# A change to a kernel

A Trainium2 kernel in raw Bass. Each change is traced through the code before it is run; then its result is given, and at the end why.

## The kernel

This version passes the check below. Parts that the changes do not touch are left out, as marked.

~~~python
import math
from contextlib import ExitStack, contextmanager
import numpy as np
import concourse.bass as bass
from concourse import mybir
F32, F32R, BF16 = mybir.dt.float32, mybir.dt.float32r, mybir.dt.bfloat16
U32, I32 = mybir.dt.uint32, mybir.dt.int32
ALU, ACT, AX = mybir.AluOpType, mybir.ActivationFunctionType, mybir.AxisListType
P = 128
B, T, D = 32, 256, 256
S = 77
H, DH = 16, 16
G, HG = 2, 8
NC, NK = T // P, D // P
# ... lines 15 to 22 left out
TOK = B * T
PAIRS = B // 2
# ... lines 25 to 28 left out
ROW = D + 1
EPS = 1e-5
LINE = T + S - 1
# ... lines 32 to 39 left out
def constants():
# ... lines 41 to 49 left out
    before = p[:, None] < p[None, :]
    k = np.arange(LINE)
    hot = np.zeros((32, LINE))
    hot[buckets(S - 1 - k), k] = 1
    a = 2 * np.pi * (np.outer(np.arange(D), np.arange(D)) % D) / D
    f = np.float32
    return {
        "c_ident": ident.astype(f), "c_head_of_dim": head_of_dim.astype(f), "c_head_of_rest": head_of_rest.astype(f),
        "c_expand": expand.reshape(H, -1).astype(f), "c_before": before.astype(f), "c_hot": hot.astype(f),
# ... lines 59 to 62 left out
def build(nc, a, out):
# ... lines 64 to 71 left out
    with keep:
        sems = {}
        def sem(name):
            if name not in sems:
                sems[name] = keep.enter_context(nc.semaphore(name))
            return sems[name]
# ... lines 78 to 82 left out
        token_id = sbuf(keep, "token_id", [P, NC])
        gates = sbuf(keep, "gates", [P, 4])
        first_row = sbuf(keep, "first_row", [P, E])
        tile_table = sbuf(keep, "tile_table", [1, 2 * NT], I32)
        sb1 = lambda name, shape, dt=F32: sbuf(part1, name, shape, dt)
        w_hi = sb1("w_hi", [P, 9, NK, D], F32R)
        w_lo = sb1("w_lo", [P, 9, NK, D], F32R)
        wg_hi = sb1("wg_hi", [P, NK, E], F32R)
        wg_lo = sb1("wg_lo", [P, NK, E], F32R)
        wg_raw = sb1("wg_raw", [P, NK, E])
        head_of_dim = sb1("head_of_dim", [P, HG])
        head_of_rest = sb1("head_of_rest", [P, HG])
        expand = sb1("expand", [H, G, KEYS], F32R)
        ident_b = sb1("ident_b", [P, P], BF16)
        ident_r = sb1("ident_r", [P, P], F32R)
        before_b = sb1("before_b", [P, P], BF16)
        ones_b = sb1("ones_b", [P, P], BF16)
        iota_e = sb1("iota_e", [P, E])
        bq = sb1("bq", [P, G])
        bk = sb1("bk", [P, 2, G])
        bv_row = sb1("bv_row", [P, D])
        bo_row = sb1("bo_row", [P, D])
# ... lines 105 to 110 stand in the diff
        bias_t = sb1("bias_t", [P, NC, G, KEYS], BF16)
        x = [sb1(f"x{u}", [P, NC, D]) for u in range(2)]
        xn = [sb1(f"xn{u}", [P, NC, D]) for u in range(2)]
        x_end = sb1("x_end", [P, NC, D])
        xr = sb1("xr", [P, NC, D])
        stats = [sb1(f"stats{u}", [P, NC, 6]) for u in range(2)]
        mv = [sb1(f"mv{u}", [P, NC, 2]) for u in range(2)]
        var = [sb1(f"var{u}", [P, NC]) for u in range(2)]
        rstd = [sb1(f"rstd{u}", [P, NC]) for u in range(2)]
        t_hi = [sb1(f"t_hi{u}", [P, NK, T], F32R) for u in range(2)]
        t_lo = [sb1(f"t_lo{u}", [P, NK, T], F32R) for u in range(2)]
        q_hi = [sb1(f"q_hi{u}", [P, G, T], F32R) for u in range(2)]
        q_lo = [sb1(f"q_lo{u}", [P, G, T], F32R) for u in range(2)]
        ctx = [sb1(f"ctx{u}", [P, NK, S]) for u in range(2)]
        c_hi = sb1("c_hi", [P, NK, 2, 2 * S0 + REST], F32R)
        c_lo = sb1("c_lo", [P, NK, 2, 2 * S0 + REST], F32R)
        SP = S + 1
        k_hi = sb1("k_hi", [P, 2, G, 2, SP], F32R)
        k_lo = sb1("k_lo", [P, 2, G, 2, SP], F32R)
        kb_hi = sb1("kb_hi", [P, 2, 2, G, KEYS], F32R)
        kb_lo = sb1("kb_lo", [P, 2, 2, G, KEYS], F32R)
# ... lines 132 to 136 left out
        neg_mx = [sb1(f"neg_mx{u}", [H, T], F32R) for u in range(2)]
        pr = [sb1(f"pr{u}", [P, G, NJ, T]) for u in range(2)]
        pr_rest = [sb1(f"pr_rest{u}", [REST, G, T]) for u in range(2)]
# ... lines 140 to 142 left out
        score = sb1("score", [P, NC, E])
# ... lines 144 to 147 left out
        hot = sb1("hot", [P, 2, NC, E])
        hot_s = sb1("hot_s", [P, 2, NC, E])
        weight = [sb1(f"weight{u}", [P, 2, NC]) for u in range(2)]
# ... lines 151 to 155 left out
        routed = [sb1(f"routed{u}", [P, 2, NC, ROW]) for u in range(2)]
# ... lines 157 to 169 left out
        wf_gate = sb1("wf_gate", [P, 1])
        half_act = sb1("half_act", [P, 1])
        half_dve = sb1("half_dve", [P, 1])
        fft_in = pr[0][:].rearrange("p g j t -> p (g j t)").rearrange("p (n k d) -> p n k d", n=4, k=NK)
        w_raw = {w: pr[1][:].rearrange("p g j t -> p (g j t)").rearrange("p (n k d) -> p n k d", n=4, k=NK)[:, n]
                 for n, w in enumerate((WQ0, WK0, WO0, WV0))}
        w_raw |= {w: t[:] for w, t in ((WQ1, x[0]), (WK1, x[1]), (WO1, xn[0]), (WV1, xn[1]))}
        WEIGHTS = ((WQ0, "wq0_t"), (WK0, "wk0_t"), (WO0, "wo0_t"), (WV0, "wv0_t"),
                   (WQ1, "L1_xattn_wq"), (WK1, "L1_xattn_wk"), (WO1, "L1_xattn_wo"), (WV1, "L1_xattn_wv"))
        rflat = [r[:].rearrange("p j c d -> p (j c d)") for r in routed]
        fft_neg, fft_ut = (rflat[0][:, n * 512:(n + 1) * 512].rearrange("p (k d) -> p k d", k=NK) for n in range(2))
        fft_vt, wf_full = (rflat[1][:, n * 512:(n + 1) * 512].rearrange("p (k d) -> p k d", k=NK) for n in range(2))
        before_f = x_end[:, 0, 0:P]
        bias_f = pr[0][:].rearrange("p g j t -> p (g j) t")
        bias_rest_f = pr_rest[0][:]
        bias_t_f = pr[1][:].rearrange("p g j t -> p (g j t)").rearrange("p (c g h s) -> p c g h s", c=NC, g=G, h=HG)
        vflat = vb[:].rearrange("p l u n -> p (l u n)")
        expand_raw = vflat[0:H, 0:G * KEYS].rearrange("p (g n) -> p g n", g=G)
        hot_raw = vflat[0:32, 1280:1280 + LINE]
        line_sb = vflat[0:H, 2600:2600 + LINE]
        bias_t_rest_f = vflat[:, 2048:2048 + NC * G * REST].rearrange("p (c g h s) -> p c g h s", c=NC, g=G, h=HG)
# ... lines 191 to 197 stand in the diff
            return bass.AP(t, part0 * row + offset, [[row, parts], *dims])
        sb2 = lambda name, shape, dt=F32: sbuf(part2, name, shape, dt)
        part1.close()
        up_hi = sb2("up_hi", [P, E, NK * HID], F32R)
        up_lo = sb2("up_lo", [P, E, NK * HID], F32R)
        down_hi = sb2("down_hi", [P, E, NH * D], F32R)
        down_lo = sb2("down_lo", [P, E, NH * D], F32R)
        raw = [sb2(f"raw{i}", [P, 1024]) for i in range(4)]
        xe = [sb2(f"xe{i}", [P, ROW]) for i in range(DEEP)]
        ids = [sb2(f"ids{i}", [P, 1], U32) for i in range(DEEP)]
        xt_hi = [sb2(f"xt_hi{i}", [P, NK, P], F32R) for i in range(2)]
        xt_lo = [sb2(f"xt_lo{i}", [P, NK, P], F32R) for i in range(2)]
        relu = [sb2(f"relu{i}", [P, HID]) for i in range(2)]
        h = [sb2(f"h{i}", [P, HID]) for i in range(2)]
        ht_hi = [sb2(f"ht_hi{i}", [P, NH, P], F32R) for i in range(2)]
        ht_lo = [sb2(f"ht_lo{i}", [P, NH, P], F32R) for i in range(2)]
        y = [sb2(f"y{i}", [P, D]) for i in range(DEEP)]
        def passes(hi_a, lo_a, hi_b, lo_b):
            return ((hi_a, hi_b), (lo_a, hi_b), (hi_a, lo_b))
        def cols(t, l, u, g, tile):
            return t[:, l, u, g, tile * P:tile * P + (P if tile < NJ else REST)]
        def carrier(engine):
            engine.sem_inc(sem("carried"), 1)
        def num(t, per, more):
            return t[0] * per + (t[1] * per + more)
        def wait(engine, name, value):
            if not isinstance(value, int) or value > 0:
                engine.wait_ge(sem(name), value)
        def half(do, a, early, slots):
            def fill(slot):
                for stage, *args in slots.get(slot, ()):
                    do[stage](*args)
# ... lines 230 to 246 left out
            fill(5)
            do["by_key"](*a, 1)
            fill(6)
            do["exp"](*a, 1)
            do["by_key"](*a, 2)
            do["exp"](*a, 2)
            fill(7)
            do["sums"](*a, 0, 0)
            do["sums"](*a, 0, 1)
            fill(8)
            do["sums"](*a, 1, 0)
            fill(9)
            do["sums"](*a, 1, 1)
            fill(10)
        def steps(*parts):
            return {n: [step for part in parts for step in part.get(n, ())] for n in range(1, 11)}
        def ffn_steps(u, t):
            return {1: [("turn", "a0", u, t, False)], 2: [("turn_low", "a0", u, t)], 3: [("output", 0, u, t)], 4: [("norm", 1, u, t)],
                    6: [("turn", "t1", u, t, False)], 7: [("turn_low", "t1", u, t), ("ffn", u, t)], 8: [("norm", 2, u, t)],
                    9: [("turn", "t2", u, t, False), ("turn_low", "t2", u, t)]}
        def router_steps(u, t, more):
# ... lines 268 to 283 stand in the diff
                half(do, (0, t, 0), True, steps(before, {4: [("values", 1, t)], 7: [("values_rest", 1, t)]}, spread_steps(0, 1, t), start_steps(1, t), after))
            def second_half(t, before):
                half(do, (1, t, 0), False, steps(before, ffn_steps(0, t), spread_steps(1, 0, t)))
            def third_half(t, more):
                n = (t[0], t[1] + 1)
                half(do, (0, t, 1), False, steps(ffn_steps(1, t), spread_steps(1, 1, t), {
                    5: [("split_ctx", 0, n), ("split_ctx", 1, n)], 7: [("keys", 0, n)]} if more else {}))
            def fourth_half(t, more):
                n = (t[0], t[1] + 1)
                extra = (spread_steps(0, 0, n), {3: [("keys", 1, n)], 4: [("values", 0, n)], 7: [("values_rest", 0, n)]},
                         start_steps(0, n)) if more else ()
                if more:
                    do["keys_taken"](n)
                half(do, (1, t, 1), True, steps(router_steps(0, t, more), *extra, choose_steps(0, t)))
            start = (0, 0)
            do["loads"](start)
            for u in range(2):
                do["load_x"](u, start)
            for u in range(2):
                do["split_ctx"](u, start)
            for l in range(2):
                do["keys"](l, start)
            for n in range(4):
                do["spread"](0, 0, start, n)
            do["values"](0, start)
            do["values_rest"](0, start)
            do["stats0"](0, start)
            do["norm"](0, 0, start)
            do["turn"]("t0", 0, start, False)
            do["turn_low"]("t0", 0, start)
            first_half(start, {}, {})
            second_half(start, {})
            with fori(0, PAIRS - 1) as it:
                t, n = (it, 0), (it, 1)
                do["loads"](n)
                third_half(t, True)
                do["load_x"](0, n)
                do["store_x"](0, t)
                fourth_half(t, True)
                do["load_x"](1, n)
                do["store_x"](1, t)
                first_half(n, steps(send_steps(0, t), router_steps(1, t, False)), choose_steps(1, t))
                second_half(n, send_steps(1, t))
            t = (PAIRS - 1, 0)
            third_half(t, False)
            do["store_x"](0, t)
            fourth_half(t, False)
            do["store_x"](1, t)
# ... lines 332 to 338 stand in the diff
            up(0, 0)
            x_turn(0, 1)
            h_turn(0, 0)
            up(0, 1)
            for j in range(1, DEEP):
                x_turn(0, j + 1)
                down(0, j - 1)
                h_turn(0, j)
                up(0, j + 1)
            with fori(0, NT // DEEP - 2) as k:
                for j in range(DEEP, 2 * DEEP):
                    x_turn(k, j + 1)
                    down(k, j - 1)
                    h_turn(k, j)
                    up(k, j + 1)
            k = NT // DEEP - 2
            for j in range(DEEP, 2 * DEEP):
                if j + 1 < 2 * DEEP:
                    x_turn(k, j + 1)
                down(k, j - 1)
                h_turn(k, j)
# ... lines 360 to 364 left out
        def _(sp):
# ... lines 366 to 394 left out
            for e in range(2):
                sp.dma_start(bias_f[e * S0:(e + 1) * S0],
                             bass.AP(line, e * LINE, [[1, S0], [2 * LINE, G * NJ], [1, T]])).then_inc(sem("tab_in"), 16)
            for hh in range(HG):
                sp.dma_start(bias_rest_f[hh * S1:(hh + 1) * S1],
                             bass.AP(line, hh * LINE + S0, [[1, S1], [HG * LINE, G], [1, T]])).then_inc(sem("tab_in"), 16)
            for c in range(NC):
                for g in range(G):
                    start = g * HG * LINE + c * P
                    sp.dma_start(bias_t_f[:, c, g], bass.AP(line, start, [[1, P], [LINE, HG], [1, S0]])).then_inc(sem("tab_in"), 16)
                    sp.dma_start(bias_t_rest_f[:, c, g], bass.AP(line, start + S0, [[1, P], [LINE, HG], [1, S1]])).then_inc(sem("tab_in"), 16)
            sp.wait_ge(sem("zero_ready"), 2)
            sp.dma_start(acc[TOK:TOK + P, :], zero_rows[:, 0:D]).then_inc(sem("acc_zero"), 16)
            sp.wait_ge(sem("setup_vec"), 1)
            sp.wait_ge(sem("setup_act"), 1)
            def loads(t):
                for u in range(2):
                    wait(sp, f"c_hi_ready{u}", num(t, 1, 0))
                    wait(sp, f"c_lo_ready{u}", num(t, 1, 0))
                    sp.dma_start(ctx[u][:], a["ctx_t"][bass.ds(num(t, 2, u), 1), :, :]
                                 .rearrange("b (k p) s -> p (b k) s", p=P)).then_inc(sem(f"ctx_in{u}"), 16)
            def load_x(u, t):
                wait(sp, f"x_added{u}", num(t, 3, 0))
                sp.dma_start(x[u][:], a["x_rows"][bass.ds(num(t, 2 * T, u * T), T), :]
                             .rearrange("(c p) d -> p c d", p=P)).then_inc(sem(f"x_in{u}"), 16)
            def store_x(u, t):
                sp.wait_ge(sem(f"x_added{u}"), num(t, 3, 3))
                sp.dma_start(acc[bass.ds(num(t, 2 * T, u * T), T), :].rearrange("(c p) d -> p c d", p=P), x_end[:])\
                  .then_inc(sem(f"x_out{u}"), 16)
            part1_order({"loads": loads, "load_x": load_x, "store_x": store_x}, sp.Fori)
            sp.wait_ge(sem("ranks_done1"), PAIRS)
            sp.wait_ge(sem("place_ready1"), PAIRS)
            for u in range(2):
                sp.wait_ge(sem(f"routed_ready{u}"), PAIRS)
                sp.wait_ge(sem(f"x_out{u}"), PAIRS * 16)
                sp.wait_ge(sem(f"scattered{u}"), PAIRS * 64)
            sp.wait_ge(sem("table_ready"), 1)
            sp.wait_ge(sem("ended"), 16 * (E + 1))
            for n in range(2 * E):
                if n >= 4:
                    sp.wait_ge(sem("part_hi"), n - 3)
                    sp.wait_ge(sem("part_lo"), n - 3)
                name, k = (("w_up_t", NK), ("w_down_t", NH))[n % 2]
                sp.dma_start(raw[n % 4][:].rearrange("p (k n) -> p k n", k=k),
                             a[name][n // 2].rearrange("(k p) n -> p k n", p=P)).then_inc(sem(f"raw_in{n % 4}"), 16)
            def load(k, j):
                if j >= DEEP:
                    sp.wait_ge(sem("xe_used"), k * DEEP + (j - DEEP + 1))
                    sp.wait_ge(sem("ids_ready"), k * DEEP + (j - DEEP + 1))
                carrier(sp)
                row = sp.value_load(tile_table[0:1, bass.ds(k * DEEP + j, 1)], min_val=0, max_val=IDLE)
                sp.dma_start(xe[j % DEEP][:], sorted_rows[bass.ds(row, P), :]).then_inc(sem(f"xe_in{j % DEEP}"), 16)
            for j in range(DEEP):
                load(0, j)
            with sp.Fori(0, NT // DEEP - 1) as k:
                for j in range(DEEP):
                    load(k, DEEP + j)
# ... lines 452 to 457 stand in the diff
                      allow_small_or_imprecise_dtypes=True).then_inc(sem("consts"), 1)
            pool.iota(first_row[:], pattern=[[CAP, E]], base=0, channel_multiplier=0,
                      allow_small_or_imprecise_dtypes=True).then_inc(sem("consts"), 1)
            pool.iota(run[:], pattern=[[CAP, E]], base=0, channel_multiplier=0,
                      allow_small_or_imprecise_dtypes=True).then_inc(sem("consts"), 1)
            pool.iota(token_id[:], pattern=[[P, NC]], base=0, channel_multiplier=1,
                      allow_small_or_imprecise_dtypes=True).then_inc(sem("consts"), 1)
            pool.iota(tile_table[:, 0:NT], pattern=[[1, NT]], base=0, channel_multiplier=0).then_inc(sem("consts"), 1)
            pool.iota(own_row[:], pattern=[[0, 1]], base=0, channel_multiplier=1,
                      allow_small_or_imprecise_dtypes=True).then_inc(sem("consts"), 1)
            pool.memset(zero_rows[:, 0:D], 0.0).then_inc(sem("zero_ready"), 1)
            pool.iota(zero_rows[:, D:ROW], pattern=[[0, 1]], base=TOK, channel_multiplier=1,
                      allow_small_or_imprecise_dtypes=True).then_inc(sem("zero_ready"), 1)
            pool.wait_ge(sem("bias_t_ready"), 2)
            pool.wait_ge(sem("small_copied"), 5)
            pool.wait_ge(sem("line_done"), 1)
            pool.memset(vb[:], 0.0).then_inc(sem("vb_zero"), 1)
            pool.wait_ge(sem("vb_zero"), 1)
            for e in range(2):
                for l in range(2):
# ... lines 478 to 486 left out
            def split_ctx(u, t):
# ... lines 488 to 492 left out
                                  ctx[u][:, :, None, S0:S].to_broadcast([P, NK, HG, S1]),
                                  c_hi[:, :, u, 2 * S0:].rearrange("p k (h s) -> p k h s", h=HG), ALU.subtract)\
                   .then_inc(sem(f"c_lo_ready{u}"), 1)
            def pow_var(s, u, t):
                pool.wait_ge(sem(f"var_ready{u}"), num(t, 4, s + 1))
                pool.tensor_tensor(rstd[u][:], var[u][:], half_power[:], ALU.pow).then_inc(sem(f"rstd_ready{u}"), 1)
            def norm(s, u, t):
                if s < 2:
                    pool.wait_ge(sem(f"xn_ready{u}"), num(t, 4, s + 1))
                    pool.tensor_tensor(x[u][:], x[u][:], (bo_row, ffn_row)[s][:, None, :].to_broadcast([P, NC, D]), ALU.add)\
                        .then_inc(sem(f"x_biased{u}"), 1)
            def spread(l, u, t, n):
                if n == 0:
                    pool.wait_ge(sem(f"k_hi_ready{l}"), num(t, 1, 1))
                    pool.wait_ge(sem(f"k_lo_ready{l}"), num(t, 1, 1))
                    wait(pool, f"sc_done{u}", num(t, 2 * (G + 1), (l - 1) * (G + 1)))
                to, k = ((kb_hi, k_hi), (kb_lo, k_lo))[n % 2]
                g = n // 2
                mask = head_of_dim[:, :, None]
                pool.tensor_tensor(to[:, l, u, g, 0:MAIN].rearrange("p (h s) -> p h s", h=HG),
                                   k[:, l, g, u, None, 0:S0].to_broadcast([P, HG, S0]), mask.to_broadcast([P, HG, S0]), ALU.mult)
# ... lines 514 to 519 stand in the diff
                pool.wait_ge(sem(f"id_ready{u}"), num(t, 1, 1))
                carrier(pool)
                for j in range(2):
                    for c in range(NC):
# ... lines 524 to 534 stand in the diff
            for e in range(E + 1):
                pool.indirect_dma_start(out=sorted_rows, out_offset=bass.IndirectOffsetOnAxis(ap=ends[:, e:e + 1], axis=0),
                                        in_=zero_rows[:], in_offset=None).then_inc(sem("ended"), 16)
            pool.wait_ge(sem("acc_zero"), 16)
            for u in range(2):
                pool.wait_ge(sem(f"x_out{u}"), 16 * PAIRS)
            with pool.Fori(0, NT // DEEP) as k:
                for j in range(DEEP):
                    pool.wait_ge(sem("y_ready"), k * DEEP + (j + 1))
                    pool.wait_ge(sem("ids_ready"), k * DEEP + (j + 1))
                    pool.wait_ge(sem("added"), k * (DEEP * 16) + j * 16)
                    carrier(pool)
                    pool.indirect_dma_start(out=acc, out_offset=bass.IndirectOffsetOnAxis(ap=ids[j][:], axis=0),
                                            in_=y[j][:], in_offset=None, compute_op=ALU.add).then_inc(sem("added"), 16)
            pool.wait_ge(sem("added"), NT * 16)
        @block.scalar
        def _(act):
            act.wait_ge(sem("small_in"), SMALL)
            act.activation(gates[:], gates[:], ACT.Tanh).then_inc(sem("gates_ready"), 1)
            act.activation(expand[:], expand_raw, ACT.Copy).then_inc(sem("small_copied"), 1)
            act.activation(ident_r[:], ident[:], ACT.Copy).then_inc(sem("small_copied"), 1)
# ... lines 556 to 572 left out
            def split_ctx(u, t):
                act.wait_ge(sem(f"ctx_in{u}"), num(t, 16, 16))
                if u == 0:
                    wait(act, "v_done1", num(t, 2, 0))
# ... lines 577 to 580 left out
            def keys(l, t):
                act.wait_ge(sem(f"k_done{l}"), num(t, 1, 1))
                for u in range(2):
                    wait(act, f"kb_ready{l}{u}", num(t, 4, 0))
# ... lines 585 to 591 left out
            def queries(u, t, l):
                act.wait_ge(sem(f"q_done{u}"), num(t, 2, l + 1))
                for g in range(G):
                    act.activation(q_hi[u][:, g], bankA[:, g * T:(g + 1) * T], ACT.Identity,
                                   bias=bq[:, g:g + 1] if l == 0 else bk[:, 1, g:g + 1]).then_inc(sem(f"q_hi_ready{u}"), 1)
            def turn_max(u, t, l):
                act.wait_ge(sem(f"mt_done{u}"), num(t, 2, l + 1))
                act.activation(neg_mx[u][:], sc[0:H, 0, 0:T], ACT.Copy, scale=-1.0).then_inc(sem(f"neg_mx_ready{u}"), 1)
            def exp(u, t, l, g):
                scale = DH ** -0.5 if l == 0 else 1.0
                if g == 0:
                    wait(act, f"pvc_done{u}", num(t, 2 * NC, l * NC))
# ... lines 604 to 610 left out
            def choose(u, t):
# ... lines 612 to 614 left out
            def weigh(u, t):
                act.wait_ge(sem(f"weight_ready{u}"), num(t, 1, 1))
                wait(act, f"scattered{u}", num(t, 64, 0))
                for j in range(2):
                    for c in range(NC):
                        last = act.activation(routed[u][:, j, c, 0:D], xr[:, c, :], ACT.Copy, scale=weight[u][:, j, c:c + 1])
                last.then_inc(sem(f"routed_ready{u}"), 1)
            part1_order({"split_ctx": split_ctx, "keys": keys, "turn": turn, "queries": queries, "turn_max": turn_max,
                         "exp": exp, "choose": choose, "weigh": weigh}, act.Fori)
            for n in range(2 * E):
                act.wait_ge(sem(f"raw_in{n % 4}"), 16 * (n // 4 + 1))
                act.activation((up_hi, down_hi)[n % 2][:, n // 2], raw[n % 4][:], ACT.Copy).then_inc(sem("part_hi"), 1)
# ... lines 627 to 642 left out
        def _(dve):
            links = [0]
            def link(ins, t=(0, 0)):
                links[0] += 1
                ins.then_inc(sem("dve_link"), 1)
                dve.wait_ge(sem("dve_link"), links[0] if isinstance(t[0], int) else t[0] * LINKS + links[0])
            dve.wait_ge(sem("fft_in"), 64)
            dve.tensor_scalar(fft_neg, fft_in[:, 3], -1.0, None, ALU.mult).then_inc(sem("fft_uv_out"), 1)
# ... lines 651 to 655 left out
            dve.wait_ge(sem("gates_ready"), 1)
            link(dve.tensor_scalar(wf_gate[:], gates[:, 2:3], 1.0 / D, None, ALU.mult))
            link(dve.tensor_scalar(bo_row[:], bo_row[:], gates[:, 0:1], None, ALU.mult))
            link(dve.tensor_scalar(ffn_row[:], ffn_row[:], gates[:, 2:3], None, ALU.mult))
            dve.wait_ge(sem("w_in"), 16 * len(WEIGHTS))
            for n, (w, _name) in enumerate(WEIGHTS):
                dve.wait_ge(sem("w_hi_ready"), n + 1)
                scale = gates[:, WO.index(w):WO.index(w) + 1] if w in WO else 1.0
                last = dve.scalar_tensor_tensor(out=w_lo[:, w], in0=w_raw[w], scalar=scale, in1=w_hi[:, w],
                                                op0=ALU.mult, op1=ALU.subtract)
            last.then_inc(sem("w_split"), 1)
            dve.wait_ge(sem("small_copied"), 5)
            dve.tensor_tensor(wg_lo[:], wg_raw[:], wg_hi[:], ALU.subtract).then_inc(sem("w_split"), 1)
            dve.wait_ge(sem("fft_done"), 1)
            dve.tensor_scalar(wf_full, sc[:, 4, :].rearrange("p (k n) -> p k n", k=NK), wf_gate[:, 0:1], None, ALU.mult)\
                .then_inc(sem("wf_sum"), 1)
            dve.wait_ge(sem("wf_sum"), 1)
            dve.wait_ge(sem("w_hi_ready"), len(WEIGHTS) + 1)
            dve.tensor_tensor(w_lo[:, WF], wf_full, w_hi[:, WF], ALU.subtract).then_inc(sem("w_split"), 1)
            dve.wait_ge(sem("bias_hi_ready"), 2)
            dve.tensor_tensor(bias_lo[:, :, 0:NJ, :], bias_f[:].rearrange("p (g j) t -> p g j t", g=G), bias_hi[:, :, 0:NJ, :], ALU.subtract)
# ... lines 677 to 683 stand in the diff
                dve.wait_ge(sem(f"k_hi_ready{l}"), num(t, 1, 1))
                for g in range(G):
                    last = dve.scalar_tensor_tensor(
                        out=k_lo[:, l, g].rearrange("p u s -> p (u s)"), in0=(bankA, bankC)[l][:, g * 2 * SP:(g + 1) * 2 * SP],
                        scalar=bk[:, l, g:g + 1], in1=k_hi[:, l, g].rearrange("p u s -> p (u s)"), op0=ALU.add, op1=ALU.subtract)
                last.then_inc(sem(f"k_lo_ready{l}"), 1)
            def stats_of(s, u, t):
                rows = x_end if s == 3 else x[u]
                if s == 0:
                    dve.wait_ge(sem(f"x_in{u}"), num(t, 16, 16))
                for c in range(NC):
                    last = dve.bn_stats(stats[u][:, c], rows[:, c])
                link(last, t)
                carrier(dve)
                for c in range(NC):
                    last = dve.bn_aggr(mv[u][:, c], stats[u][:, c])
                link(last, t)
                dve.tensor_scalar(var[u][:], mv[u][:, :, 1], EPS, None, ALU.add).then_inc(sem(f"var_ready{u}"), 1)
            def norm(s, u, t):
                dve.wait_ge(sem(f"rstd_ready{u}"), num(t, 4, s + 1))
                if s == 3:
                    wait(dve, f"routed_ready{1 - u}", num(t, 1, u))
                rows, to = (x_end, xr) if s == 3 else (x[u], xn[u])
                for c in range(NC):
                    last = dve.tensor_scalar(to[:, c], rows[:, c], mv[u][:, c, 0:1], rstd[u][:, c:c + 1], ALU.subtract, ALU.mult)
# ... lines 709 to 713 left out
            def add_x(s, u, t):
# ... lines 715 to 717 left out
                else:
                    wait(dve, f"x_out{1 - u}", num(t, 16, 16 * u))
                dve.tensor_tensor((x_end if s == 2 else x[u])[:].rearrange("p c d -> p (c d)"), x[u][:].rearrange("p c d -> p (c d)"),
                                  bankB[:], ALU.add).then_inc(sem(f"x_added{u}"), 1)
                dve.wait_ge(sem(f"x_added{u}"), num(t, 3, s + 1))
                stats_of(s + 1, u, t)
            def values(u, t):
                dve.wait_ge(sem(f"v_done{u}"), num(t, 2, 1))
                for l in range(2):
                    for e in range(2):
# ... lines 728 to 730 left out
                        if l == 0:
                            last = dve.tensor_tensor(dst, src, view(bv_row, e * DH, pat, e * S0, S0), ALU.add)
# ... lines 733 to 735 left out
            def values_rest(u, t):
                dve.wait_ge(sem(f"v_done{u}"), num(t, 2, 2))
                wait(dve, f"v_ready{1 - u}", num(t, 2, 2 * u))
                link(dve.tensor_tensor(v_tmp[:], bankA[0:REST, 0:D], bv_row[0:REST, :], ALU.add), t)
                for g in range(G):
                    mask = head_of_rest[0:REST, :, None].to_broadcast([REST, HG, DH])
                    dve.tensor_tensor(vr[:, 0, u, g, :, 0:DH], v_tmp[:, g * P:(g + 1) * P].rearrange("p (h d) -> p h d", h=HG), mask, ALU.mult)
                    last = dve.tensor_tensor(vr[:, 1, u, g, :, 0:DH], bankA[0:REST, D + g * P:D + (g + 1) * P].rearrange("p (h d) -> p h d", h=HG), mask, ALU.mult)
                last.then_inc(sem(f"v_ready{u}"), 1)
            def queries_low(u, t, l, g):
                dve.wait_ge(sem(f"q_hi_ready{u}"), num(t, 2 * G, l * G + G))
                dve.scalar_tensor_tensor(
                    out=q_lo[u][:, g], in0=bankA[:, g * T:(g + 1) * T], scalar=bq[:, g:g + 1] if l == 0 else bk[:, 1, g:g + 1],
                    in1=q_hi[u][:, g], op0=ALU.add, op1=ALU.subtract).then_inc(sem(f"q_lo_ready{u}"), 1)
            def by_token(u, t, l, n):
                dve.wait_ge(sem(f"m_done{u}"), num(t, 10, l * 5 + n + 1))
                if n < NC * G:
                    b = TOKEN_BANKS[n]
                    c, g = b // G, b % G
                    dve.tensor_reduce(mx[u][:, c, g * HG:(g + 1) * HG], sc[:, b, :].rearrange("p (h s) -> p h s", h=HG),
                                      AX.X, ALU.max).then_inc(sem(f"m_read{u}"), 1)
                else:
                    dve.tensor_reduce(mx_rest[:].rearrange("p c h -> p (c h)"), sc[:, 4, 0:NC * G * REST].rearrange("p (h s) -> p h s", s=S1),
                                      AX.X, ALU.max).then_inc(sem(f"m_read{u}"), 1)
            def join_max(u, t, l):
                dve.wait_ge(sem(f"m_read{u}"), num(t, 10, l * 5 + 5))
                dve.tensor_tensor(mx[u][:], mx[u][:], mx_rest[:], ALU.max).then_inc(sem(f"mx_ready{u}"), 1)
            def sums(u, t, l, c, g):
                if g == 0:
                    return
                o = sc[:, c, 0:H * VW].rearrange("p (h v) -> p h v", v=VW)
                dve.wait_ge(sem(f"pvc_done{u}"), num(t, 2 * NC, l * NC + c + 1))
                link(dve.reciprocal(rden[:, c], o[:, :, DH]), t)
                dve.tensor_tensor(xn[u][:, c].rearrange("p (h d) -> p h d", d=DH), o[:, :, 0:DH],
                                  rden[:, c, :, None].to_broadcast([P, H, DH]), ALU.mult).then_inc(sem(f"attn_ready{u}"), 1)
# ... lines 771 to 776 stand in the diff
                for c in range(NC):
                    last = dve.max(top[:, c], biased[:, c])
                link(last, t)
                carrier(dve)
# ... lines 781 to 787 stand in the diff
                                             top_f[:, :, j:j + 1].to_broadcast([P, NC, E]), ALU.is_equal)
# ... lines 789 to 804 stand in the diff
                link(dve.tensor_tensor(place_e[:], ranks[:, 0:NC * E].rearrange("p (c e) -> p c e", c=NC),
                                       run[:, None, :].to_broadcast([P, NC, E]), ALU.add), t)
                link(dve.tensor_tensor(place_e[:, 1], ranks[:, NC * E:NC * E + E], place_e[:, 1], ALU.add), t)
                for c in range(NC):
                    link(dve.tensor_tensor(run[:], ranks[:, (NC + c) * E:(NC + c + 1) * E], run[:], ALU.add), t)
                for j in range(2):
# ... lines 811 to 816 stand in the diff
                before = links[0]
                with dve.Fori(start, end) as it:
                    yield it
                    assert links[0] - before == LINKS, links[0] - before
                links[0] = before + (end - start) * LINKS
            part1_order({
# ... lines 823 to 829 stand in the diff
            after(dve.tensor_scalar(ends_f[:, 0:E], run[:], own_row[:, 0:1], None, ALU.add))
            after(dve.tensor_scalar(ends_f[:, E:E + 1], own_row[:], float(IDLE), None, ALU.add))
            dve.tensor_copy(ends[:], ends_f[:]).then_inc(sem("ends_ready"), 1)
            after(dve.tensor_tensor(count[:], run[:], first_row[:], ALU.subtract))
            after(dve.tensor_scalar(count_i[:], count[:], float(P - 1), None, ALU.add))
            after(dve.tensor_scalar(tiles_i[:], count_i[:], P.bit_length() - 1, None, ALU.arith_shift_right))
            after(dve.tensor_copy(tiles_f[:], tiles_i[:]))
            after(dve.tensor_copy(until[:, 0:1], tiles_f[:, 0:1]))
            for e in range(1, E):
                after(dve.tensor_tensor(until[:, e:e + 1], until[:, e - 1:e], tiles_f[:, e:e + 1], ALU.add))
            after(dve.scalar_tensor_tensor(out=shift[:, 1:E], in0=until[:, 0:E - 1], scalar=float(-P), in1=first_row[:, 1:E],
                                           op0=ALU.mult, op1=ALU.add))
            after(dve.tensor_copy(step_of[:, 0:1], shift[:, 1:2]))
            after(dve.tensor_tensor(step_of[:, 1:E - 1], shift[:, 2:E], shift[:, 1:E - 1], ALU.subtract))
            after(dve.tensor_scalar(rows_f[:], tile_no[:], float(P), None, ALU.mult))
            after(dve.tensor_scalar(expert_f[:], tile_no[:], until[0:1, 0:1], None, ALU.is_ge))
            for e in range(1, E):
                after(dve.tensor_scalar(past[:], tile_no[:], until[0:1, e - 1:e], None, ALU.is_ge))
                after(dve.scalar_tensor_tensor(out=rows_f[:], in0=past[:], scalar=step_of[0:1, e - 1:e], in1=rows_f[:],
                                               op0=ALU.mult, op1=ALU.add))
                if e > 1:
                    after(dve.tensor_tensor(expert_f[:], expert_f[:], past[:], ALU.add))
            after(dve.tensor_scalar(past[:], tile_no[:], until[0:1, E - 1:E], None, ALU.is_lt))
            after(dve.tensor_scalar(rows_f[:], rows_f[:], float(-IDLE), None, ALU.add))
            after(dve.tensor_tensor(rows_f[:], rows_f[:], past[:], ALU.mult))
            after(dve.tensor_scalar(rows_f[:], rows_f[:], float(IDLE), None, ALU.add))
# ... lines 856 to 858 left out
                dve.wait_ge(sem("part_hi"), n + 1)
                dve.tensor_tensor((up_lo, down_lo)[n % 2][:, n // 2], raw[n % 4][:], (up_hi, down_hi)[n % 2][:, n // 2], ALU.subtract)\
                    .then_inc(sem("part_lo"), 1)
# ... lines 862 to 869 left out
            def up_part(k, j):
                dve.wait_ge(sem("relu_ready"), k * DEEP + (j + 1))
                dve.scalar_tensor_tensor(out=h[j % 2][:], in0=sc[:, 2 + j % 2, :], scalar=0.0, in1=relu[j % 2][:], op0=ALU.max, op1=ALU.mult)\
# ... lines 873 to 879 left out
        def _(pe):
# ... lines 881 to 899 left out
            def keys(l, t):
# ... lines 901 to 903 left out
                if l == 0:
                    wait(pe, "q_lo_ready0", num(t, 2 * G, 0))
# ... lines 906 to 913 left out
            def values(u, t):
                if u == 0:
                    wait(pe, "q_lo_ready1", num(t, 2 * G, 0))
# ... lines 917 to 925 left out
            def turn(name, u, t, more):
# ... lines 927 to 935 left out
                for k in range(NK):
                    for c in range(NC):
                        last = pe.transpose(bankC[:, k * T + c * P:k * T + (c + 1) * P], rows[:, c, k * P:(k + 1) * P], ident[:])
# ... lines 939 to 949 left out
            def output(l, u, t):
                if (u, l) == (0, 0):
                    wait(pe, "place_ready1", num(t, 1, 0))
# ... lines 953 to 955 left out
            def ffn(u, t):
                rows_by("t1", u, WF, t)
            def queries(u, t, l):
# ... lines 959 to 961 left out
                for g in range(G):
                    part = slice(g * P, (g + 1) * P)
                    last = product(bankA[:, g * T:(g + 1) * T],
                                   [(w[:, WQ[l], k, part], m[:, k]) for k in range(NK) for w, m in passes(w_hi, w_lo, t_hi[u], t_lo[u])])
                last.then_inc(sem(f"q_done{u}"), 1)
            def by_token(u, t, l, n):
# ... lines 968 to 971 left out
                if n in (1, 3):
                    wait(pe, f"attn_ready{1 - u}", num(t, 2 * NC, (l + u) * NC - (n == 1)))
# ... lines 974 to 986 left out
            def by_key(u, t, l, g):
# ... lines 988 to 991 left out
                for gg, j in [(g, j) for j in range(NJ)] if g < G else [(n, NJ) for n in range(G)]:
                    rows = P if j < NJ else REST
                    dst = sc[:, 2 * gg + j // 2, (j % 2) * T:(j % 2 + 1) * T] if j < NJ else sc[0:REST, 4, gg * T:(gg + 1) * T]
# ... lines 995 to 1011 left out
            def gate(u, t):
# ... lines 1013 to 1018 left out
            def places(u, t):
                pe.wait_ge(sem(f"hot_ready{u}"), num(t, 1, 1))
# ... lines 1021 to 1026 left out
            part1_order({
                "keys": keys, "keys_taken": keys_taken, "values": values, "values_rest": values_rest, "turn": turn, "output": output, "ffn": ffn,
                "queries": queries, "by_token": by_token, "turn_max": turn_max, "by_key": by_key, "sums": sums, "gate": gate,
                "places": places,
            }, pe.Fori)
            pe.wait_ge(sem("part_hi"), 2 * E)
            pe.wait_ge(sem("part_lo"), 2 * E)
# ... lines 1034 to 1065 left out
def kernel(**inputs):
# ... lines 1067 to 1071 left out
    arrays["wq0_t"] = arrays.pop("L0_xattn_Wq").T
    arrays["wk0_t"] = kv[:D].T
    arrays["wv0_t"] = kv[D:].T
    arrays["wo0_t"] = arrays.pop("L0_xattn_Wo").T
    arrays["w_gate_t"] = arrays.pop("L1_ffn_gate_w").T
# ... lines 1077 to 1086 left out
    return result[:TOK].reshape(B, T, D)
~~~

## The check

Each version is built for the chip and then run in the instruction-level simulator with its race detector on. The run must end, and the outputs must be finite and agree with the reference within bounds. A version can fail by a data race, a semaphore race, a deadlock, NaN or inf, wrong values, a read of memory that it has not written, or a refusal by the build. The simulator fills memory that was never written with NaN and refuses most reads of bytes that still belong to an earlier tile.

## Change 1, to the kernel above

~~~diff
--- before.py
+++ after.py
@@ -105,6 +105,7 @@
         ffn_row = sb1("ffn_row", [P, D])
         eb_row = sb1("eb_row", [P, E])
         table = sb1("table", [32, H])
+        rows_each = sb1("rows_each", [P, NC])
         half_power = sb1("half_power", [P, NC])
         bias_hi = sb1("bias_hi", [P, G, NJ + 1, T], F32R)
         bias_lo = sb1("bias_lo", [P, G, NJ + 1, T], F32R)
@@ -191,7 +192,7 @@
         bank_ht = (sc[:, 4], bankC[:])
         SMALL = 16 * 16
         TABLES = 16 * (2 + HG + 4 * NC)
-        LINKS = 56
+        LINKS = 52
         TOKEN_BANKS = (2, 0, 3, 1)
         def view(t, offset, dims, part0=0, parts=P):
             row = t[:].ap[0][0]
@@ -268,16 +269,16 @@
             return {1: [("turn", "a1", u, t, False)], 2: [("turn_low", "a1", u, t)], 3: [("output", 1, u, t)], 4: [("norm", 3, u, t)],
                     6: [("turn", "t3", u, t, more)], 7: [("turn_low", "t3", u, t)], 8: [("gate", u, t), ("choose", u, t)]}
         def choose_steps(u, t):
-            return {10: [("weights", u, t)]}
+            return {9: [("columns", u, t)], 10: [("places", u, t), ("weights", u, t)]}
         def send_steps(u, t):
-            return {1: [("places", u, t)], 3: [("weigh", u, t)], 5: [("send", u, t)]}
+            return {3: [("weigh", u, t)], 5: [("send", u, t)]}
         def start_steps(u, t):
             return {5: [("stats0", u, t)], 7: [("norm", 0, u, t)], 8: [("turn", "t0", u, t, False)], 9: [("turn_low", "t0", u, t)]}
         def spread_steps(l, u, t):
             return {4: [("spread", l, u, t, 0)], 6: [("spread", l, u, t, 1)], 8: [("spread", l, u, t, 2), ("spread", l, u, t, 3)]}
         def part1_order(do, fori):
             every = ("queries", "by_token", "join_max", "queries_low", "turn_max", "by_key", "exp", "sums", "turn", "turn_low", "output",
-                     "norm", "ffn", "gate", "choose", "weights", "places", "stats0", "spread", "weigh", "send", "split_ctx", "keys", "values",
+                     "norm", "ffn", "gate", "choose", "columns", "weights", "places", "stats0", "spread", "weigh", "send", "split_ctx", "keys", "values",
                      "values_rest", "keys_taken", "loads", "load_x", "store_x")
             do = {name: do.get(name, lambda *args: None) for name in every}
             def first_half(t, before, after):
@@ -332,7 +333,7 @@
             for slot in steps(send_steps(0, t), router_steps(1, t, False), choose_steps(1, t)).values():
                 for stage, *args in slot:
                     do[stage](*args)
-            for stage in ("places", "weigh", "send"):
+            for stage in ("weigh", "send"):
                 do[stage](1, t)
         def in_order(fori, up, x_turn, down, h_turn):
             x_turn(0, 0)
@@ -452,6 +453,7 @@
         @block.gpsimd
         def _(pool):
             pool.memset(half_power[:], -0.5).then_inc(sem("consts"), 1)
+            pool.memset(rows_each[:], float(T)).then_inc(sem("consts"), 1)
             pool.memset(bk[:, 1, :], 0.0).then_inc(sem("consts"), 1)
             pool.memset(ones_b[:], 1.0).then_inc(sem("consts"), 1)
             pool.iota(iota_e[:], pattern=[[1, E]], base=0, channel_multiplier=0,
@@ -514,6 +516,26 @@
                 pool.tensor_tensor(to[:, l, u, g, MAIN:KEYS].rearrange("p (h s) -> p h s", h=HG),
                                    k[:, l, g, u, None, S0:S].to_broadcast([P, HG, S1]), mask.to_broadcast([P, HG, S1]), ALU.mult)\
                     .then_inc(sem(f"kb_ready{l}{u}"), 1)
+            def weights(u, t):
+                pool.wait_ge(sem(f"hot_ready{u}"), num(t, 1, 1))
+                wait(pool, f"routed_ready{u}", num(t, 1, 0))
+                wait(pool, f"scattered{u}", num(t, 64, 0))
+                for j in range(2):
+                    last = pool.tensor_tensor(hot_s[:, j], hot[:, j], score[:], ALU.mult)
+                last.then_inc(sem(f"halved{u}"), 1)
+                step = 1
+                for width in (4, 2):
+                    pool.wait_ge(sem(f"halved{u}"), num(t, 3, step))
+                    pool.tensor_tensor(hot_s[:, :, :, 0:width], hot_s[:, :, :, 0:width], hot_s[:, :, :, width:2 * width], ALU.add)\
+                        .then_inc(sem(f"halved{u}"), 1)
+                    step += 1
+                pool.wait_ge(sem(f"halved{u}"), num(t, 3, 3))
+                pool.tensor_tensor(weight[u][:], hot_s[:, :, :, 0], hot_s[:, :, :, 1], ALU.add).then_inc(sem(f"weight_ready{u}"), 1)
+                for j in range(2):
+                    last = pool.tensor_copy(routed[u][:, j, :, D], token_id[:])
+                last.then_inc(sem(f"id_ready{u}"), 1)
+                pool.wait_ge(sem(f"id_ready{u}"), num(t, 1, 1))
+                pool.tensor_tensor(token_id[:], token_id[:], rows_each[:], ALU.add).then_inc(sem("id_next"), 1)
             def send(u, t):
                 pool.wait_ge(sem(f"place_ready{u}"), num(t, 1, 1))
                 pool.wait_ge(sem(f"routed_ready{u}"), num(t, 1, 1))
@@ -524,11 +546,11 @@
                         pool.indirect_dma_start(
                             out=sorted_rows, out_offset=bass.IndirectOffsetOnAxis(ap=place[u][:, j, c:c + 1], axis=0),
                             in_=routed[u][:, j, c, :], in_offset=None).then_inc(sem(f"scattered{u}"), 16)
-            pool.wait_ge(sem("consts"), 9)
+            pool.wait_ge(sem("consts"), 10)
             pool.wait_ge(sem("setup_vec"), 1)
             part1_order({
                 "split_ctx": split_ctx, "stats0": lambda u, t: pow_var(0, u, t), "output": lambda l, u, t: pow_var(2 * l + 1, u, t),
-                "ffn": lambda u, t: pow_var(2, u, t), "norm": norm, "spread": spread, "send": send,
+                "ffn": lambda u, t: pow_var(2, u, t), "norm": norm, "spread": spread, "weights": weights, "send": send,
             }, pool.Fori)
             pool.wait_ge(sem("ends_ready"), 1)
             pool.wait_ge(sem("zero_ready"), 2)
@@ -677,7 +699,7 @@
             dve.tensor_tensor(bias_lo[0:REST, :, NJ, :], bias_rest_f, bias_hi[0:REST, :, NJ, :], ALU.subtract).then_inc(sem("bias_lo_ready"), 1)
             dve.wait_ge(sem("bias_t_ready"), 2)
             dve.wait_ge(sem("bias_lo_ready"), 1)
-            dve.wait_ge(sem("consts"), 9)
+            dve.wait_ge(sem("consts"), 10)
             dve.tensor_copy(half_dve[:], gates[:, 0:1]).then_inc(sem("setup_vec"), 1)
             dve.wait_ge(sem("v_ones"), 16)
             def keys(l, t):
@@ -771,6 +793,7 @@
             def choose(u, t):
                 dve.wait_ge(sem(f"es_ready{u}"), num(t, 1, 1))
                 link(dve.tensor_scalar(e1[:], es[u][:], 1.0, None, ALU.add), t)
+                wait(dve, f"weight_ready{1 - u}", num(t, 1, u))
                 link(dve.reciprocal(score[:], e1[:]), t)
                 link(dve.tensor_tensor(biased[:], score[:], eb_row[:, None, :].to_broadcast([P, NC, E]), ALU.add), t)
                 carrier(dve)
@@ -781,7 +804,7 @@
                 for c in range(NC):
                     last = dve.max_index(top_i[:, c], top[:, c], biased[:, c])
                 link(last, t)
-            def weights(u, t):
+            def columns(u, t):
                 link(dve.tensor_copy(top_f[:], top_i[:, :, 0:2]), t)
                 for j in range(2):
                     last = dve.tensor_tensor(hot[:, j], iota_e[:, None, :].to_broadcast([P, NC, E]),
@@ -789,16 +812,6 @@
                 link(last, t)
                 wait(dve, f"ranks_done{1 - u}", num(t, 1, u))
                 dve.tensor_tensor(hot_sum[:], hot[:, 0], hot[:, 1], ALU.add).then_inc(sem(f"hot_ready{u}"), 1)
-                for j in range(2):
-                    last = dve.tensor_tensor(hot_s[:, j], hot[:, j], score[:], ALU.mult)
-                link(last, t)
-                wait(dve, f"routed_ready{u}", num(t, 1, 0))
-                wait(dve, f"scattered{u}", num(t, 64, 0))
-                dve.tensor_reduce(weight[u][:], hot_s[:], AX.X, ALU.add).then_inc(sem(f"weight_ready{u}"), 1)
-                for j in range(2):
-                    last = dve.tensor_copy(routed[u][:, j, :, D], token_id[:])
-                last.then_inc(sem(f"id_ready{u}"), 1)
-                link(dve.tensor_scalar(token_id[:], token_id[:], float(T), None, ALU.add), t)
             def places(u, t):
                 dve.wait_ge(sem(f"ranks_done{u}"), num(t, 1, 1))
                 ranks = bankB
@@ -811,6 +824,7 @@
                     last = dve.tensor_tensor(hot_p[:, j], hot[:, j], place_e[:], ALU.mult)
                 link(last, t)
                 link(dve.tensor_reduce(place_f[:], hot_p[:], AX.X, ALU.add), t)
+                wait(dve, f"scattered{u}", num(t, 64, 0))
                 dve.tensor_copy(place[u][:], place_f[:]).then_inc(sem(f"place_ready{u}"), 1)
             @contextmanager
             def loop(start, end):
@@ -823,7 +837,7 @@
                 "keys": keys, "stats0": lambda u, t: stats_of(0, u, t), "norm": norm, "turn_low": turn_low,
                 "output": lambda l, u, t: add_x(2 * l, u, t), "ffn": lambda u, t: add_x(1, u, t), "values": values,
                 "values_rest": values_rest, "queries_low": queries_low, "by_token": by_token, "join_max": join_max, "sums": sums,
-                "choose": choose, "weights": weights, "places": places,
+                "choose": choose, "columns": columns, "places": places,
             }, loop)
             after = link
             after(dve.tensor_copy(tile_no[:], tile_table[:, 0:NT]))
~~~

### Trace

1. The hunks in order.
   - `rows_each` [P, NC] fp32 is added to part1, 8 bytes of data per partition.
   - `LINKS` goes from 56 to 52.
   - `choose_steps` gains `columns` in slot 9 and `places` before `weights` in slot 10. `send_steps` loses `places`, and `every` gains `columns`.
   - The tail no longer runs `places(1)` separately.
   - Pool gets a memset of `rows_each` on `consts`.
   - Pool gets `weights`, touching `hot`, `score`, `hot_s`, `weight`, `routed[..., D]`, `token_id` and semaphores `halved{u}`, `weight_ready{u}`, `id_ready{u}`, `id_next`.
   - The two printed `consts` waits go from 9 to 10.
   - DVE `choose` waits on `weight_ready{1 - u}`. `columns` keeps the hot part, and `places` gains a `scattered{u}` wait.

2. Constants. Pool increments `consts` for half_power, bk, ones_b, iota_e, first_row, run, token_id, tile_table and own_row, nine in all; `rows_each` makes ten. Both printed waits ask for 10. Whether an omitted line also waits on `consts` cannot be read.

3. Links. The removed `weights` tail held `link(last, t)` after hot_s and a link on token_id, two per call. The loop body calls it for u=0 and u=1, so 4 go and 56 - 4 = 52. `places` keeps its links and still runs twice per body: places(0) in fourth_half and places(1) in first_half. The assertion holds.

4. Shapes and values. `hot_s[:, :, :, 0:4]` is [P, 2, 2, 4]: partition plus three dims, all in SBUF. The widths 4, 2, 1 cover eight experts. E is not printed, but `raw` of 1024 columns and four [P, E, 1024] fp32 arrays take 16384·E bytes; E=8 needs 128 KiB, 16 cannot fit, and `dve.max` returns eight. The tree fits E=8. One nonzero per row keeps the sum exact, and the in-place add aligns output exactly with in0.

5. `halved{u}` rises by 1 + 2 = 3 per call. At t=0 the waits are 1, 2, 3; at t=7 they are 22, 23, 24; at t=15, 46, 47, 48. Each is met by the Pool op before it, so every RAW on hot_s has a wait. Pool core k serves the same 16 partitions each time.

6. May DVE overwrite `hot` or `score` while Pool reads? `choose(0, t)` waits `weight_ready1 >= t`, and `choose(1, t)` waits `weight_ready0 >= t+1`, both before `reciprocal(score)`. Pool's multiply reads finish before its chain reaches weight_ready. `hot` is rewritten later, in `columns`. Both are closed. In the other direction, `hot_ready` sits on an op after `link(last, t)`, and score was linked, so Pool reads finished data.

7. Removed DVE waits: `routed_ready{u} >= t` guarded `weight[u]`, and `scattered{u} >= 64t` guarded routed's column D and, in program order, `place[u]`. Pool now has both before writing weight and routed. `wait(dve, f"scattered{u}", num(t, 64, 0))` stands before the place copy. Nothing is lost.

8. token_id. The copies are followed by `pool.wait_ge(sem(f"id_ready{u}"), num(t, 1, 1))` before the in-place add, closing that WAR. The next call reads token_id with no wait on `id_next`. Is that RAW open? Before its copies, the call waits on `halved` increments from Pool ops issued after the add. The GpSimd queue is strict FIFO per core, and the lanes belong to the same core, so those waits cover the add. The values are T·(2t+u) + 128c + p, as before.

9. bankB. places(0, t) moves to fourth_half slot 10, after output(1, 0) in slot 3. Its `hot_ready0` wait comes after DVE's add_x read of bankB. The next writer is output(1, 1) in first_half slot 3, which needs the t_lo that DVE `turn_low` makes in slot 2, after its places reads. places(1, t) moves to first_half slot 10; the next writer is output(0, 0, n), with `wait(pe, "place_ready1", num(t, 1, 0))`, value t+1 there. PE's omitted waits in places cannot be checked.

10. Cycles. DVE columns is in slot 9, so `hot_ready` exists before PE reaches slot 10. DVE places waits for ranks_done, while PE's sums(1,1) before it need earlier DVE work only. `columns(1)` wants `ranks_done0 >= t+1`, supplied in the preceding half. `scattered1 >= 64t` comes from second_half slot 5 of the previous trip. ACT weigh(0, t) in slot 3 needs weight_ready0 from Pool slot 10 before it; norm(3, 1) in slot 4 follows. No cycle shows. At t=0 zero waits are skipped or met at once. In the tail the slot walk runs columns, places, weights for u=1, then weigh and send; `hot_ready{u}`, `ranks_done{u}`, `place_ready{u}`, `weight_ready{u}`, `id_ready{u}` and `routed_ready{u}` reach 16.

11. End of part1. The last `token_id + rows_each` reads part1 memory, and part2 reuses those addresses. `id_next` has no waiter. The offset of `rows_each` is near 47 KB, which falls in `up_lo`, written by DVE after `raw_in`. Is the read ordered? SP waits `scattered1 >= PAIRS*64` and `ended >= 16*(E+1)` before loading raw. Those DMAs are issued by Pool after the add, and the Trainium skill's GPSIMD page warns that consecutive Pool instructions are no barrier between cores, although each core takes its own instructions in order. Descriptor generation runs on a pair of cores, so a strict reading leaves this access resting on queue order alone. In simulated time the distance is very large: weigh, four scatters, the table and nine more DMAs lie between. hot_s is safe, since its last read precedes the waited `id_ready1`.

12. Weighing. All data paths, counts and bank reuse close on printed lines. The riskiest new access is the final rows_each read; the nearest closing line is `sp.wait_ge(sem(f"scattered{u}"), PAIRS * 64)`, through Pool's strict FIFO. If the detector does not credit Pool compute before a Pool DMA, a data race would be reported there. The forecast is a pass, with that and the omitted waits as residual risk.

Verdict before the run: it passes the check (chance of passing: 72 in 100).

### Result

The version failed with a data race.

~~~text
RaceCondition: Single-core race (core 0)
WRITE(up_lo) without proper synchronization with prior op READ(rows_each) which is Pool instruction #1182, but this WRITE is only synchronized with Pool instructions through #1181.
Prior Instruction I-730 :  PL TensorTensor wait:S[id_ready1]>=16 out=[dt.float32@token_id_set:[[2, 128], [1, 2]]] in=[dt.float32@token_id_set:[[2, 128], [1, 2]], dt.float32@rows_each_set:[[2, 128], [1, 2]]] op=AluOpType.add  update:S[id_next]++1
Current Instruction I-2324 : DVE TensorTensor wait:S[part_hi]>=7 out=[dt.float32r@up_lo_set+3072:[[8192, 128], [1, 1024]]] in=[dt.float32@raw2_set:[[1024, 128], [1, 1024]], dt.float32r@up_hi_set+3072:[[8192, 128], [1, 1024]]] op=AluOpType.subtract  update:S[part_lo]++1
~~~

## Trying a fix

Step 11 named this fault: Pool #1182 (I-730) reads `rows_each`, its `id_next` has no waiter, and `scattered1` only carries Pool through #1181 to the DVE write of `up_lo` (I-2324). SP must wait for all 2 * PAIRS = 32 increments before any `raw` load.

~~~diff
--- before.py
+++ after.py
@@ -432,4 +432,5 @@
             sp.wait_ge(sem("table_ready"), 1)
             sp.wait_ge(sem("ended"), 16 * (E + 1))
+            sp.wait_ge(sem("id_next"), 2 * PAIRS)
             for n in range(2 * E):
                 if n >= 4:
~~~

The wait on `id_next` orders the last add before every `raw` load, and `raw_in` and `part_hi` carry that order to the DVE writes of `up_lo`. Each of 16 trips calls Pool `weights` twice, so the count reaches 32 and no deadlock arises, since Pool needs nothing from those loads for these adds. The residual risk is another unordered part1 access, or wrong values, that the first stop hid. Chance of passing: 88 in 100.

The patched version passed the check.

The run confirms that the SP wait orders the add before the write; the patched version was not run on a chip. It cures the fault and gives up only overlap of the add with the `raw` loads. "SP must wait" is too strong: a Pool wait on `id_next` before its `ended` DMAs would likely serve. "Each of 16 trips" is wrong: the loop makes 15, and the tail supplies the last two increments.

## Why change 1 failed

What orders a later phase behind a Pool compute instruction is a wait met only once that instruction has completed, for instance through its own semaphore, that of a later Pool compute instruction or that of an explicit drain. The message bears this out, and the Trainium skill's GPSIMD page warns that a later Pool instruction is no barrier between cores. Before the change, `link` waited for the token update. On a chip (not run) the racing read feeds only a final `token_id` that no printed line reads, so by the printed lines no output would suffer.

The trace in hindsight. Step 11 had the exact pair and saw that the access rested "on queue order alone", then leaned on "In simulated time the distance is very large". Distance orders nothing. Step 12 offered `sp.wait_ge(sem(f"scattered{u}"), PAIRS * 64)` "through Pool's strict FIFO" as the closing line, against the warning that step 11 had just cited.

The printed code showed the gap. `send` waits for `place_ready`, `routed_ready` and `id_ready`, all of which can be met without the add having completed. The removed `link(dve.tensor_scalar(token_id[:], token_id[:], float(T), None, ALU.add), t)` waited for its update and read no second tensor. The move to Pool dropped the wait and added a part1 operand. The patched version supplies that missing wait on SP.

The counts of steps 2, 3 and 5 hold: ten `consts` increments, `LINKS` 52, and `halved` reaching 48.

To carry over. When a moved instruction reads a buffer whose bytes a later phase reuses, follow to the new writer a semaphore that proves its completion: its own, that of a later compute instruction of the same engine, as in step 8, or that of an explicit drain. A DMA issued later on the Pool queue, unless Pool waited for that completion or drained before issuing it, or a long gap in time, does not stand for its completion.
